# A change to a kernel

A Trainium2 kernel in Tile for eight cores. Each change is traced through the code before it is run; then its result is given, and at the end why.

## The inputs

From the reference program:

~~~python
kernel_name = 'mk_hybrid_d1_jaxref_r8_a6402f'
~~~

The reference program's inputs, by name, type and shape, before any split over the cores:

~~~text
L0_attn_a_x: bfloat16 [16, 512, 128]
L0_attn_a_w_in: bfloat16 [384, 128]
L0_attn_a_b_in: bfloat16 [384]
L0_attn_a_w_out: bfloat16 [128, 128]
L0_attn_a_b_out: bfloat16 [128]
L0_attn_b_Wqkv: bfloat16 [384, 128]
L0_attn_b_Wo: bfloat16 [128, 128]
L0_attn_b_log_xi: bfloat16 [16]
L0_attn_b_pi_gate_logit: bfloat16 [16]
L0_attn_b_e_gate_logit: bfloat16 [16]
L0_ffn_gate_w: bfloat16 [16, 128]
L0_ffn_Wg: bfloat16 [16, 256, 128]
L0_ffn_Wu: bfloat16 [16, 256, 128]
L0_ffn_Wd: bfloat16 [16, 128, 256]
L0_ffn_Ws_g: bfloat16 [256, 128]
L0_ffn_Ws_u: bfloat16 [256, 128]
L0_ffn_Ws_d: bfloat16 [128, 256]
~~~

## The kernel

This version passes the check below. Parts that the changes do not touch are left out, as marked.

~~~python
import math
import numpy as np
import concourse.bass as bass
import concourse.tile as tile
from concourse import mybir
F32 = mybir.dt.float32
BF = mybir.dt.bfloat16
HF = mybir.dt.float16
I32 = mybir.dt.int32
AF = mybir.ActivationFunctionType
OP = mybir.AluOpType
AX = mybir.AxisListType
NB = 2
H = 16
RS8 = 1.0 / math.sqrt(8.0)
NEG = -30000.0
BOUND = 60.0
MAGIC = 12582912.0
def input_shard_spec():
    return {"L0_attn_a_x": (("core_a", "core_b", "hbm"), None, None)}
def _consts():
    p = np.arange(128)
# ... lines 23 to 40 left out
def kernel(tc, ins, outs):
    nc = tc.nc
    V, A, G, T, S = nc.vector, nc.scalar, nc.gpsimd, nc.tensor, nc.sync
# ... lines 44 to 49 left out
    with es:
        cp = es.enter_context(tc.tile_pool(name="cp", bufs=1))
        wp = es.enter_context(tc.tile_pool(name="wp", bufs=2))
        pp = es.enter_context(tc.tile_pool(name="pp", bufs=2, space=bass.MemoryType.PSUM))
        def PW(name="W"):
            return pp.tile([128, 512], F32, name="pw", tag="W", bufs=3)
        def PWB():
            return pp.tile([128, 1024], HF, name="pwb", tag="W", bufs=3)
        def PS2():
            return pp.tile([128, 2, 512], F32, name="ps2", tag="S", bufs=2)
        PX = ins["L0_attn_a_x"]
        xs_all = cp.tile([128, NB, 128], BF, name="xs")
        S.dma_start(out=xs_all[:], in_=PX[:, :, :].rearrange("b (p r) d -> p b r d", r=4)[:, :, 0, :])
        xs = [xs_all[:, b:b + 1, :] for b in range(NB)]
        cf = cp.tile([128, cf_np.shape[1]], F32, name="cf")
        S.dma_start(out=cf[:], in_=cf_d[:, :])
        winT = cp.tile([128, 1, 384], BF, name="winT")
        S.dma_start_transpose(out=winT[:], in_=ins["L0_attn_a_w_in"][:, :])
        binb = cp.tile([128, 384], BF, name="binb")
        S.dma_start(out=binb[:], in_=ins["L0_attn_a_b_in"][:].unsqueeze(0).to_broadcast([128, 384]))
        cb = cp.tile([128, cb_np.shape[1]], HF, name="cb")
        S.dma_start(out=cb[:], in_=cb_d[:, :])
        gv = cp.tile([128, 3, 16], BF, name="gv")
        for i, nm in enumerate(["L0_attn_b_pi_gate_logit", "L0_attn_b_e_gate_logit", "L0_attn_b_log_xi"]):
            S.dma_start(out=gv[:, i, :], in_=ins[nm][:].unsqueeze(0).to_broadcast([128, 16]))
        woaT = cp.tile([128, 1, 128], BF, name="woaT")
        S.dma_start_transpose(out=woaT[:], in_=ins["L0_attn_a_w_out"][:, :])
        bout = cp.tile([1, 128], BF, name="bout")
        S.dma_start(out=bout[:], in_=ins["L0_attn_a_b_out"][:].unsqueeze(0))
        xb_all = cp.tile([128, NB, 4, 128], BF, name="xb")
        S.dma_start(out=xb_all[:], in_=PX[:, :, :].rearrange("b (j p) d -> p b j d", p=128))
        xb = [xb_all[:, b] for b in range(NB)]
        gwT = cp.tile([128, 1, 16], BF, name="gwT")
        S.dma_start_transpose(out=gwT[:], in_=ins["L0_ffn_gate_w"][:, :])
        wqkvT = cp.tile([128, 1, 384], BF, name="wqkvT")
        S.dma_start_transpose(out=wqkvT[:], in_=ins["L0_attn_b_Wqkv"][:, :])
        wobT = cp.tile([128, 1, 128], BF, name="wobT")
        S.dma_start_transpose(out=wobT[:], in_=ins["L0_attn_b_Wo"][:, :])
        wsg = cp.tile([128, 1, 256], BF, name="wsg")
        S.dma_start_transpose(out=wsg[:], in_=ins["L0_ffn_Ws_g"][:, :])
        wsu = cp.tile([128, 1, 256], BF, name="wsu")
        S.dma_start_transpose(out=wsu[:], in_=ins["L0_ffn_Ws_u"][:, :])
        wsd = cp.tile([128, 2, 128], BF, name="wsd")
        S.dma_start_transpose(out=wsd[:], in_=ins["L0_ffn_Ws_d"][:, :])
        wgT = cp.tile([128, 1, 4096], BF, name="wgT")
        S.dma_start_transpose(out=wgT[:], in_=ins["L0_ffn_Wg"][:, :, :].rearrange("e f d -> (e f) d"))
        wuT = cp.tile([128, 1, 4096], BF, name="wuT")
        S.dma_start_transpose(out=wuT[:], in_=ins["L0_ffn_Wu"][:, :, :].rearrange("e f d -> (e f) d"))
        wdT = cp.tile([128, 2, 2048], BF, name="wdT")
        S.dma_start_transpose(out=wdT[:], in_=ins["L0_ffn_Wd"][:, :, :].rearrange("e d f -> (e d) f"))
        o = 0
        def take(w):
            nonlocal o
            r = cb[:, o:o + w]
            o += w
            return r
# ... lines 106 to 119 left out
        zeros = cp.tile([1, 288], HF, name="zeros")
        G.memset(zeros[:], 0.0)
        QK, VA = [], []
        for b in range(NB):
            t = cp.tile([128, 4, 2, 16, 32], HF, name=f"QK{b}")
            V.memset(t[:].rearrange("p j c h r -> p (j c h r)"), 0.0)
            QK.append(t)
            v = cp.tile([128, 4, 16, 9], HF, name=f"VA{b}")
            G.memset(v[:], 1.0)
            VA.append(v)
        gw32 = cp.tile([128, 16], F32, name="gw32")
        G.tensor_copy(gw32[:], gwT[:, 0, :])
        win32 = cp.tile([128, 384], F32, name="win32")
        G.tensor_copy(win32[:], winT[:, 0, :])
        woa32 = cp.tile([128, 128], F32, name="woa32")
        G.tensor_copy(woa32[:], woaT[:, 0, :])
        def layernorm(x, nb, outb, out32=None):
            st = wp.tile([128, 4, 6], F32, name="st")
            mv = wp.tile([128, 4, 2], F32, name="mv")
            for j in range(nb):
                V.bn_stats(st[:, j, :], x[:, j, :])
            for j in range(nb):
                V.bn_aggr(mv[:, j, :], st[:, j, :])
            ve = wp.tile([128, 4], F32, name="ve")
            V.tensor_scalar(ve[:, 0:nb], mv[:, 0:nb, 1], 1e-5, None, op0=OP.add)
            rs = wp.tile([128, 4], F32, name="rs")
            G.tensor_tensor(rs[:, 0:nb], ve[:, 0:nb], mhalf[:, 0:nb], op=OP.pow)
            for j in range(nb):
                dst = out32 if out32 is not None else outb
                V.tensor_scalar(dst[:, j, :], x[:, j, :], mv[:, j, 0:1], rs[:, j:j + 1],
                                op0=OP.subtract, op1=OP.mult)
            if out32 is not None and outb is not None:
                G.tensor_copy(outb[:, 0:nb, :], out32[:, 0:nb, :])
        def attn_a(b):
            xn = wp.tile([128, 1, 128], F32, name="xna")
            layernorm(xs[b], 1, None, xn)
            pt = PW()
            T.transpose(pt[:, 0:128], xn[:, 0, :], identf)
            xnT = wp.tile([128, 128], F32, name="xnaT")
            V.tensor_copy(xnT[:], pt[:, 0:128])
            pq = PW()
            T.matmul(pq[:, 0:384], xnT[:], win32[:], start=True, stop=True)
            qkv = wp.tile([128, 48, 8], F32, name="qkva", bufs=1)
            V.tensor_tensor(qkv[:].rearrange("p h d -> p (h d)"), pq[:, 0:384], binb[:], op=OP.add)
            qk = wp.tile([128, 32, 32], HF, name="qka", bufs=1)
            G.memset(qk[:], 0.0)
            G.memset(qk[:, 16:32, 24:25], 1.0)
            V.tensor_copy(qk[:, :, 0:8], qkv[:, 0:32, :])
            V.tensor_tensor(qk[:, 0:16, 8:16], qkv[:, 0:16, :], qk[:, 0:16, 0:8], op=OP.subtract)
            V.tensor_tensor(qk[:, 16:32, 16:24], qkv[:, 16:32, :], qk[:, 16:32, 0:8], op=OP.subtract)
            G.tensor_copy(qk[:, 0:16, 16:24], qk[:, 0:16, 0:8])
            G.tensor_copy(qk[:, 16:32, 8:16], qk[:, 16:32, 0:8])
            va = wp.tile([128, 16, 17], HF, name="vaa")
            G.memset(va[:, :, 16:17], 1.0)
            V.tensor_copy(va[:, :, 0:8], qkv[:, 32:48, :])
            V.tensor_tensor(va[:, :, 8:16], qkv[:, 32:48, :], va[:, :, 0:8], op=OP.subtract)
            ptq = PWB()
            for g in range(8):
                T.transpose(ptq[:, 128 * g:128 * g + 128], qk[:, 4 * g:4 * g + 4, :], ident)
            qkT = wp.tile([128, 8, 128], HF, name="qkaT", bufs=1)
            V.tensor_copy(qkT[:], ptq[:].rearrange("p (a b) -> p a b", b=128))
            def QT(h, sg_):
                return qkT[32 * (h % 4):32 * (h % 4) + 24, h // 4, 64 * sg_:64 * sg_ + 64]
            def KT(h, sg_):
                return qkT[32 * (h % 4):32 * (h % 4) + 24, 4 + h // 4, 64 * sg_:64 * sg_ + 64]
            mx = wp.tile([128, 4, 4], F32, name="mxa")
            for t2 in range(2):
                s1 = PS2()
                s1v = s1[:, :, 0:256].rearrange("p a (g k) -> p a g k", k=64)
                for g in range(4):
                    for a in range(2):
# ... lines 191 to 194 left out
                for a in range(2):
                    T.matmul(s1v[:, a], ident, mqa.unsqueeze(1).to_broadcast([128, 4, 64]), start=False, stop=True,
                             skip_group_check=True)
                V.tensor_reduce(out=mx[:, 2 * t2:2 * t2 + 2, :], in_=s1v, axis=AX.X, op=OP.max)
            V.tensor_scalar(qk[:, 0:16, 24].rearrange("p (g a) -> p a g", a=4), mx[:], -1.0, None, op0=OP.mult)
            ptq2 = PWB()
            for g in range(4):
                T.transpose(ptq2[:, 128 * g:128 * g + 128], qk[:, 4 * g:4 * g + 4, :], ident)
            qT2 = wp.tile([128, 4, 128], HF, name="qaT2")
            V.tensor_copy(qT2[:], ptq2[:, 0:512].rearrange("p (a b) -> p a b", b=128))
            pT = wp.tile([128, 4, 4, 64], HF, name="pTa")
            for t2 in range(2):
                s2 = PS2()
                s2v = s2[:, :, 0:256].rearrange("p a (g k) -> p a g k", k=64)
                for g in range(4):
                    for a in range(2):
                        r0 = 32 * (2 * t2 + a)
                        for sg_ in range(2):
                            sl = slice(64 * sg_, 64 * sg_ + 64)
                            T.matmul(s2v[sl, a, g, :], qkT[r0:r0 + 25, 4 + g, sl], qT2[r0:r0 + 25, g, sl],
                                     start=(g == 0), stop=False, skip_group_check=True)
                for a in range(2):
                    T.matmul(s2v[:, a], ident, mka.unsqueeze(1).to_broadcast([128, 4, 64]), start=False, stop=True,
                             skip_group_check=True)
                A.activation(out=pT[:, 2 * t2:2 * t2 + 2], in_=s2v, func=AF.Exp, scale=RS8)
            po = PW()
            pov = po[:, 0:272].rearrange("p (h d) -> p h d", d=17)
            for h in range(H):
                for sg_ in range(2):
                    sl = slice(64 * sg_, 64 * sg_ + 64)
                    T.matmul(pov[sl, h, :], pT[sl, h % 4, h // 4, :], va[sl, h, :], start=True, stop=True,
                             skip_group_check=True)
            rc = wp.tile([128, 16], F32, name="rca")
            V.reciprocal(rc[:], pov[:, :, 16])
            ol = wp.tile([128, 16, 8], F32, name="ola")
            V.tensor_copy(ol[:], pov[:, :, 8:16])
            on = wp.tile([128, 16, 8], F32, name="ona")
            V.tensor_tensor(on[:], pov[:, :, 0:8], ol[:], op=OP.add)
            V.tensor_tensor(on[:], on[:], rc[:].unsqueeze(2).to_broadcast([128, 16, 8]), op=OP.mult)
            pot = PW()
            T.transpose(pot[:, 0:128], on[:].rearrange("p h d -> p (h d)"), identf)
            oT = wp.tile([128, 128, 4], F32, name="oTa", bufs=1)
            G.memset(oT[:], 0.0)
            V.tensor_copy(oT[:, :, 0], pot[:, 0:128])
            oTf = oT[:].rearrange("p s r -> p (s r)")
            pr = PW()
            for j in range(4):
                js = slice(128 * j, 128 * j + 128)
                T.matmul(pr[:, js], oTf[:, js], woa32[:], start=True, stop=False)
                T.matmul(pr[:, js], ind[0:1, js], bout[:], start=False, stop=True)
            x1 = wp.tile([128, 4, 128], F32, name="x1", tag=f"x1_{b}", bufs=1)
            V.tensor_tensor(x1[:], pr[:].rearrange("p (j d) -> p j d", d=128), xb[b], op=OP.add)
            return x1
        def ffn(b, x, li, y=None):
            h32 = wp.tile([128, 4, 128], F32, name="h32", bufs=1)
            hb = wp.tile([128, 4, 128], HF, name="hb")
            layernorm(x, 4, hb, h32)
            pt = PW()
            for j in range(4):
                T.transpose(pt[:, 128 * j:128 * j + 128], h32[:, j, :], identf)
            hT32 = wp.tile([128, 512], F32, name="hT32", bufs=1)
            A.copy(hT32[:], pt[:])
            hT = wp.tile([128, 512], HF, name="hT")
            V.tensor_copy(hT[:], pt[:])
            pl = PW()
            lg = pl[:, 0:64].rearrange("p (j e) -> p j e", e=16)
            for j in range(4):
                T.matmul(lg[:, j, :], hT32[:, 128 * j:128 * j + 128], gw32[:], start=True, stop=True)
            mx = wp.tile([128, 4], F32, name="mxg")
            V.tensor_reduce(out=mx[:], in_=lg, axis=AX.X, op=OP.max)
            lm = wp.tile([128, 4, 16], F32, name="lm")
            V.tensor_tensor(lm[:], lg, mx[:].unsqueeze(2).to_broadcast([128, 4, 16]), op=OP.subtract)
            ex = wp.tile([128, 4, 16], F32, name="ex")
            A.activation(out=ex[:], in_=lm[:], func=AF.Exp)
            sm = wp.tile([128, 4], F32, name="smg")
            V.tensor_reduce(out=sm[:], in_=ex[:], axis=AX.X, op=OP.add)
            rc = wp.tile([128, 4], F32, name="rcg")
            V.reciprocal(rc[:], sm[:])
            sc = wp.tile([128, 2, 2, 16], F32, name="sc")
            V.tensor_tensor(sc[:].rearrange("p b a e -> p a b e"), ex[:].rearrange("p (a b) e -> p a b e", b=2),
                            rc[:].rearrange("p (a b) -> p a b", b=2).unsqueeze(3).to_broadcast([128, 2, 2, 16]),
                            op=OP.mult)
            scb = wp.tile([128, 2, 2, 16], HF, name="scb")
            G.tensor_copy(scb[:], sc[:])
            ps = PW()
            for par in range(2):
                T.transpose(ps[0:32, 128 * par:128 * par + 128], sc[:, par].rearrange("p a e -> p (a e)"), identf)
            scT = wp.tile([32, 256], F32, name="scT")
            V.tensor_copy(scT[:], ps[0:32, 0:256])
            top = wp.tile([32, 64], F32, name="top")
            wk = wp.tile([32, 256], F32, name="wk")
            cur = scT
            for r in range(8):
                V.max(top[:, 8 * r:8 * r + 8], cur[:])
                if r < 7:
                    V.match_replace(wk[:], top[:, 8 * r:8 * r + 8], cur[:], -1e30)
                    cur = wk
            tsw = wp.tile([32, 64], F32, name="tsw")
            V.stream_shuffle(tsw[:], top[:], [(i + 16) % 32 for i in range(32)])
            tm = wp.tile([32, 64], F32, name="tm")
            V.tensor_tensor(tm[:], top[:], tsw[:, ::-1], op=OP.max)
            thr = wp.tile([32, 1], F32, name="thr")
            V.tensor_reduce(out=thr[:], in_=tm[:], axis=AX.X, op=OP.min)
            msk = wp.tile([32, 256], HF, name="msk")
            V.tensor_scalar(msk[:], scT[:], thr[:], None, op0=OP.is_ge)
            pm = PWB()
            for par in range(2):
                T.transpose(pm[:, 32 * par:32 * par + 32], msk[:, 128 * par:128 * par + 128], ident[0:32, 0:32])
            mt = wp.tile([128, 2, 2, 16], HF, name="mt")
# ... lines 304 to 310 left out
                         start=(i == 0), stop=False, skip_group_check=True)
            T.matmul(pc[:, 0:64], tri, mt[:].rearrange("p a b e -> p (a b e)"), start=False, stop=True,
                     skip_group_check=True)
            pmk = wp.tile([128, 4, 16, 2], HF, name="pmk")
            V.tensor_tensor(pmk[:], pos.unsqueeze(3).to_broadcast([128, 4, 16, 2]),
                            mtv.unsqueeze(3).to_broadcast([128, 4, 16, 2]), op=OP.mult)
            sel = wp.tile([128, 4, 16, 64], HF, name="sel")
            for j in range(4):
                V.tensor_tensor(sel[:, j].rearrange("p e (s t) -> p e s t", t=2), iota1,
                                pmk[:, j].unsqueeze(2).to_broadcast([128, 16, 32, 2]), op=OP.is_equal)
            self_ = sel[:].rearrange("p j e s -> p j (e s)")
            xg = wp.tile([128, 16, 64], HF, name="xg")
            for n in range(2):
                pg = PW()
                for j in range(4):
                    T.matmul(pg[:], hb[:, j, :], self_[:, j, 512 * n:512 * n + 512], start=(j == 0), stop=(j == 3))
                dst = xg[:, 8 * n:8 * n + 8, :].rearrange("p e s -> p (e s)")
                src = pg[:]
                if n == 0:
                    V.tensor_copy(dst, src)
                else:
                    A.copy(dst, src)
            pwt = PW()
            wv = pwt[:, 0:16].rearrange("p (q e) -> p q e", e=2)
            for q in range(8):
                for j in range(4):
                    T.matmul(wv[:, q, :], self_[:, j, 128 * q:128 * q + 128],
                             scb[:, j % 2, j // 2, 2 * q:2 * q + 2], start=(j == 0), stop=(j == 3), skip_group_check=True)
            wsl = wp.tile([128, 8], F32, name="wsl")
            V.tensor_copy(wsl[0:64, :], wv[0:64, :, 0])
            V.tensor_copy(wsl[64:128, :], wv[64:128, :, 1])
            selT = wp.tile([128, 8, 512], HF, name="selT")
            for q2 in range(4):
                ptb = PWB()
                for qq in range(2):
                    q = 2 * q2 + qq
                    for j in range(4):
# ... lines 348 to 351 left out
                    V.tensor_copy(dst, ptb[:])
                else:
                    A.copy(dst, ptb[:])
            hs = wp.tile([128, 2, 512], HF, name="hs")
            gl = wp.tile([128, 512], HF, name="gls")
            for f in range(2):
                gu = PS2()
                T.matmul(gu[:, 0, :], wsg[:, 0, 128 * f:128 * f + 128], hT[:], start=True, stop=True)
                T.matmul(gu[:, 1, :], wsu[:, 0, 128 * f:128 * f + 128], hT[:], start=True, stop=True)
                gl = wp.tile([128, 512], HF, name="gls")
                A.activation(out=gl[:], in_=gu[:, 0, :], func=AF.Gelu)
                V.tensor_tensor(hs[:, f, :], gl[:], gu[:, 1, :], op=OP.mult)
            eo = wp.tile([128, 8, 128], HF, name="eo")
            for e4 in range(4):
                gu = PS2()
                g4 = gu[:, 0, :].rearrange("p (e f s) -> p e f s", f=2, s=64)
                u4 = gu[:, 1, :].rearrange("p (e f s) -> p e f s", f=2, s=64)
                for ee in range(4):
# ... lines 370 to 376 left out
                gl = wp.tile([128, 512], HF, name="gle")
                A.activation(out=gl[:], in_=gu[:, 0, :], func=AF.Gelu)
                he = wp.tile([128, 4, 2, 64], HF, name="he")
# ... lines 380 to 387 left out
                                 skip_group_check=True)
                V.tensor_tensor(eo[:, 2 * e4:2 * e4 + 2, :], pe_[:, 0:256].rearrange("p (q d) -> p q d", d=128),
                                wsl[:, 2 * e4:2 * e4 + 2].unsqueeze(2).to_broadcast([128, 2, 128]), op=OP.mult)
            po = PW()
            for j in range(4):
                js = slice(128 * j, 128 * j + 128)
                for f in range(2):
# ... lines 395 to 397 left out
            if y is None:
                y = wp.tile([128, 4, 128], F32, name="xf", tag=f"xf{li}_{b}", bufs=1)
            V.tensor_tensor(y[:], po[:].rearrange("p (j d) -> p j d", d=128), x[:], op=OP.add)
            return y
        def make_qT(b):
            qT = []
            for g in range(4):
                ptb = PWB()
                for c in range(2):
                    for j in range(4):
                        T.transpose(ptb[:, 512 * c + 128 * j:512 * c + 128 * j + 128],
                                    QK[b][:, j, c, 4 * g:4 * g + 4, :], ident)
                t = wp.tile([128, 2, 512], HF, name="qkT", tag=f"qkT{g}")
                V.tensor_copy(t[:].rearrange("p c t -> p (c t)"), ptb[:])
                qT.append(t)
            return qT
        def attn_b(b, x):
            xn = wp.tile([128, 4, 128], HF, name="xnb")
            layernorm(x, 4, xn)
            pt = PWB()
            for j in range(4):
                T.transpose(pt[:, 128 * j:128 * j + 128], xn[:, j, :], ident)
            xnT = wp.tile([128, 512], HF, name="xnbT")
            V.tensor_copy(xnT[:], pt[:, 0:512])
            qk, va = QK[b], VA[b]
            tcv = tcos[:].rearrange("p (j g) -> p j g", j=4)
            tsv = tsin[:].rearrange("p (j g) t -> p j g t", j=4)
            for j in range(4):
                pq = PW()
                T.matmul(pq[:, 0:384], xnT[:, 128 * j:128 * j + 128], wqkvT[:, 0, :], start=True, stop=True)
                t1 = wp.tile([128, 2, 64, 2], F32, name="t1")
                t2 = wp.tile([128, 2, 64, 2], F32, name="t2")
                for c in range(2):
                    pv = pq[:, 128 * c:128 * c + 128].rearrange("p (g t) -> p g t", t=2)
                    V.tensor_tensor(t1[:, c], pv, tcv[:, j, :].unsqueeze(2).to_broadcast([128, 64, 2]), op=OP.mult)
                    V.tensor_tensor(t2[:, c], pv[:, :, ::-1], tsv[:, j], op=OP.mult)
                G.tensor_tensor(qk[:, j, :, :, 0:8],
                                t1[:].rearrange("p c (h f) t -> p c h (f t)", h=16),
                                t2[:].rearrange("p c (h f) t -> p c h (f t)", h=16), op=OP.add)
                A.copy(va[:, j, :, 0:8], pq[:, 256:384].rearrange("p (h d) -> p h d", d=8))
            n2 = wp.tile([128, 4, 2, 16], F32, name="n2", bufs=1)
            for j in range(4):
                sq = wp.tile([128, 2, 16, 8], F32, name="sq", bufs=1)
                G.tensor_tensor(sq[:], qk[:, j, :, :, 0:8], qk[:, j, :, :, 0:8], op=OP.mult)
                V.tensor_reduce(out=n2[:, j].rearrange("p c h -> p (c h)"),
                                in_=sq[:].rearrange("p c h d -> p (c h) d"), axis=AX.X, op=OP.add)
            V.tensor_scalar(n2[:], n2[:], 1e-12, None, op0=OP.max)
            n1 = wp.tile([128, 16], F32, name="n1")
            V.tensor_reduce(out=n1[:], in_=n2[:, :, 1, :].rearrange("p j h -> p h j"), axis=AX.X, op=OP.max)
            pn = PW()
            T.transpose(pn[0:16, 0:128], n1[:], identf)
            km = wp.tile([16, 1], F32, name="km")
            V.tensor_reduce(out=km[:], in_=pn[0:16, 0:128], axis=AX.X, op=OP.max)
            dg = wp.tile([16, 16], F32, name="dg")
            V.tensor_scalar(dg[:], identf[0:16, 0:16], km[:], None, op0=OP.mult)
            pf = PW()
            T.matmul(pf[:, 0:16], onesf[0:16, :], dg[:], start=True, stop=True)
            qk2 = wp.tile([128, 4, 16], F32, name="qk2")
            V.tensor_tensor(qk2[:], n2[:, :, 0, :], pf[:, 0:16].unsqueeze(1).to_broadcast([128, 4, 16]), op=OP.mult)
            A.activation(out=qk2[:], in_=qk2[:], func=AF.Ln)
            A.activation(out=qk2[:], in_=qk2[:], func=AF.Exp, scale=0.5)
            V.tensor_scalar(qk2[:], qk2[:], -1.0, BOUND * math.sqrt(8.0), op0=OP.mult, op1=OP.add)
            V.tensor_scalar(qk[:, :, 0, :, 12], qk2[:], 0.0, None, op0=OP.min)
            qT = make_qT(b)
            on = wp.tile([128, 4, 16, 8], HF, name="onb")
            rmin = wp.tile([128, 2], F32, name="rmin")
            for hf in range(2):
                po = pp.tile([128, 4, 8, 9], F32, name="po", tag="O", bufs=1)
                T.matmul(po[:], zeros[0:1, 0:128], zeros[0:1, 0:288], start=True, stop=False, skip_group_check=True)
                for hp in range(4):
                    for kbs in ((0,), (1,), (2, 3)):
                        ps = PS2()
                        offs = {}
                        n = 0
                        for kb in kbs:
                            offs[kb] = n
                            n += 512 - 128 * kb
                        for kb in kbs:
# ... lines 476 to 480 left out
                            for i in range(2):
                                h = 8 * hf + 2 * hp + i
                                r0 = 32 * (h % 4)
                                t = qT[h // 4]
                                T.matmul(ps[:, i, c0:c0 + w], t[r0:r0 + 13, 1, 128 * kb:128 * kb + 128],
                                         t[r0:r0 + 13, 0, 128 * kb:512], start=False, stop=True,
                                         skip_group_check=True)
                        pT = wp.tile([128, 2, 512], BF, name="pTb", bufs=4)
                        A.activation(out=pT[:, :, 0:n], in_=ps[:, :, 0:n], func=AF.Exp, scale=RS8)
                        for i in range(2):
                            h = 8 * hf + 2 * hp + i
                            for kb in kbs:
                                for qb in range(kb, 4):
                                    c0 = offs[kb] + 128 * (qb - kb)
                                    T.matmul(po[:, qb, h % 8, :], pT[:, i, c0:c0 + 128], va[:, kb, h, :],
                                             start=False, stop=(kb == qb), skip_group_check=True)
                V.tensor_reduce(out=rmin[:, hf:hf + 1], in_=po[:, :, :, 8], axis=AX.XY, op=OP.min)
                rc = wp.tile([128, 4, 8], F32, name="rcb")
                V.reciprocal(rc[:], po[:, :, :, 8])
                for j in range(4):
                    V.tensor_tensor(on[:, j, 8 * hf:8 * hf + 8, :], po[:, j, :, 0:8],
                                    rc[:, j, :].unsqueeze(2).to_broadcast([128, 8, 8]), op=OP.mult)
            V.tensor_scalar(bad[:, 2 * b:2 * b + 2], rmin[:], 1e-27, None, op0=OP.is_lt)
            return out_b(b, x, on)
        def out_b(b, x, on):
            ptb = PWB()
            for j in range(4):
                T.transpose(ptb[:, 128 * j:128 * j + 128], on[:, j].rearrange("p h d -> p (h d)"), ident)
            oT = wp.tile([128, 512], HF, name="oTb")
            V.tensor_copy(oT[:], ptb[:, 0:512])
            pr = PW()
            for j in range(4):
                js = slice(128 * j, 128 * j + 128)
                T.matmul(pr[:, js], oT[:, js], wobT[:, 0, :], start=True, stop=True)
            x3 = wp.tile([128, 4, 128], F32, name="x3", tag=f"x1_{b}", bufs=1)
            V.tensor_tensor(x3[:], pr[:].rearrange("p (j d) -> p j d", d=128), x[:], op=OP.add)
            return x3
        def attn_b_slow(b, x):
            qT = make_qT(b)
            va = VA[b]
            on = wp.tile([128, 4, 16, 8], HF, name="onb")
            for h in range(H):
                r0 = 32 * (h % 4)
                t = qT[h // 4]
                for qb in range(4):
                    nk = 128 * (qb + 1)
                    ps = PW()
                    T.matmul(ps[:, nk - 128:nk], ident, mk_qk, start=True, stop=False, skip_group_check=True)
                    T.matmul(ps[:, 0:nk], t[r0:r0 + 12, 0, 128 * qb:128 * qb + 128], t[r0:r0 + 12, 1, 0:nk],
                             start=False, stop=True, skip_group_check=True)
                    mx = wp.tile([128, 1], F32, name="mxs")
                    V.tensor_reduce(out=mx[:], in_=ps[:, 0:nk], axis=AX.X, op=OP.max)
                    nm = wp.tile([128, 1], F32, name="nms")
                    V.tensor_scalar(nm[:], mx[:], -RS8, None, op0=OP.mult)
                    pe_ = wp.tile([128, 512], HF, name="pes", bufs=1)
                    A.activation(out=pe_[:, 0:nk], in_=ps[:, 0:nk], func=AF.Exp, scale=RS8, bias=nm[:])
                    ptb = PWB()
                    for kb in range(qb + 1):
                        T.transpose(ptb[:, 128 * kb:128 * kb + 128], pe_[:, 128 * kb:128 * kb + 128], ident)
                    pts = wp.tile([128, 512], HF, name="pts", bufs=1)
                    V.tensor_copy(pts[:, 0:nk], ptb[:, 0:nk])
                    po = PW()
                    for kb in range(qb + 1):
                        T.matmul(po[:, 0:9], pts[:, 128 * kb:128 * kb + 128], va[:, kb, h, :],
                                 start=(kb == 0), stop=(kb == qb))
                    rc = wp.tile([128, 1], F32, name="rcs")
                    V.reciprocal(rc[:], po[:, 8:9])
                    V.tensor_scalar(on[:, qb, h, :], po[:, 0:8], rc[:], None, op0=OP.mult)
            return out_b(b, x, on)
        x1 = [attn_a(b) for b in range(NB)]
        ge = cp.tile([128, 3, 16], F32, name="ge")
        A.activation(out=ge[:], in_=gv[:], func=AF.Exp, scale=-1.0)
        sg = cp.tile([128, 2, 16], F32, name="sg")
        V.tensor_scalar(sg[:], ge[:, 0:2, :], 1.0, None, op0=OP.add)
        sgr = cp.tile([128, 2, 16], F32, name="sgr")
        V.reciprocal(sgr[:], sg[:])
        cdec = cp.tile([128, 16], F32, name="cdec")
        V.tensor_tensor(cdec[:], sgr[:, 1, :], ge[:, 2, :], op=OP.mult)
        V.tensor_scalar(cdec[:], cdec[:], math.sqrt(8.0), None, op0=OP.mult)
        chi = cp.tile([128, 16], HF, name="chi")
        V.tensor_copy(chi[:], cdec[:])
        clo = cp.tile([128, 16], HF, name="clo")
        V.tensor_tensor(clo[:], cdec[:], chi[:], op=OP.subtract)
        th = cp.tile([128, 4, 16, 4], F32, name="th")
# ... lines 565 to 568 left out
        nn = cp.tile([128, 256], F32, name="nn")
        V.tensor_scalar(nn[:], thf, 1.0 / (2 * math.pi), MAGIC, op0=OP.mult, op1=OP.add)
        V.tensor_scalar(nn[:], nn[:], MAGIC, None, op0=OP.subtract)
        rr = cp.tile([128, 256], F32, name="rr")
# ... lines 573 to 575 left out
        ra = cp.tile([128, 256], F32, name="ra")
        V.scalar_tensor_tensor(ra[:], rr[:], -1.0, rr[:], op0=OP.mult, op1=OP.min)
        V.tensor_scalar(ra[:], ra[:], math.pi / 2, None, op0=OP.add)
        tcos = cp.tile([128, 256], F32, name="tcos")
        A.activation(out=tcos[:], in_=ra[:], func=AF.Sin)
        tsin = cp.tile([128, 256, 2], F32, name="tsin")
        A.activation(out=tsin[:, :, 1], in_=rr[:], func=AF.Sin)
        V.tensor_scalar(tsin[:, :, 0], tsin[:, :, 1], -1.0, None, op0=OP.mult)
        def aug(b):
            t = QK[b]
            for r, src in ((8, chi), (9, clo)):
                G.tensor_copy(t[:, :, 0, :, r], src[:].unsqueeze(1).to_broadcast([128, 4, 16]))
                G.tensor_scalar(t[:, :, 1, :, r + 2], src[:].unsqueeze(1).to_broadcast([128, 4, 16]), -1.0, None,
                                op0=OP.mult)
                G.tensor_copy(t[:, :, 0, :, r + 2], posc.unsqueeze(2).to_broadcast([128, 4, 16]))
                G.tensor_copy(t[:, :, 1, :, r], posc.unsqueeze(2).to_broadcast([128, 4, 16]))
            G.memset(t[:, :, 1, :, 12], 1.0)
        for b in range(NB):
            aug(b)
        bad = cp.tile([128, 4], F32, name="bad")
        x2, x3, x4 = [None] * 2, [None] * 2, [None] * 2
        for b in range(NB):
            x4[b] = cp.tile([128, 4, 128], BF, name=f"x4_{b}")
        x2[0] = ffn(0, x1[0], 0)
        x3[0] = attn_b(0, x2[0])
        x2[1] = ffn(1, x1[1], 0)
        x3[1] = attn_b(1, x2[1])
        ffn(0, x3[0], 1, x4[0])
        ffn(1, x3[1], 1, x4[1])
        pb = PW()
        T.matmul(pb[0:1, 0:4], onesf[:, 0:1], bad[:], start=True, stop=True)
        fl = wp.tile([1, 1], F32, name="fl")
        V.tensor_reduce(out=fl[:], in_=pb[0:1, 0:4], axis=AX.X, op=OP.add)
        fi = wp.tile([1, 1], I32, name="fi")
        V.tensor_copy(fi[:], fl[:])
        nbad = nc.values_load(fi[0:1, 0:1], engines=(mybir.EngineType.Activation, mybir.EngineType.PE,
                                                     mybir.EngineType.DVE, mybir.EngineType.Pool),
                              min_val=0, max_val=512)
        with tc.If(nbad > 0):
            for b in range(NB):
                ffn(b, attn_b_slow(b, x2[b]), 1, x4[b])
        ov = out[:, :, :].rearrange("(r b) (j p) d -> b p r j d", b=2, p=128)
        for b in range(NB):
            ev = QK[b][:].rearrange("p j c h r -> p (j c h r)").rearrange("p (r f) -> p r f", r=8).bitcast(BF)
            mine = x4[b][:].rearrange("p j d -> p (j d)")
            with tc.collective(replica_groups=[list(range(8))], shared_outs=[ev], sems=1) as cc:
                (recv,) = cc.sems
# ... lines 623 to 627 left out
~~~

## The check

Each version is built for the chip and then run in the instruction-level simulator with its race detector on. The run must end, and the outputs must be finite and agree with the reference within bounds. A version can fail by a data race, a semaphore race, a deadlock, NaN or inf, wrong values, a read of memory that it has not written, or a refusal by the build. The simulator fills memory that was never written with NaN and refuses most reads of bytes that still belong to an earlier tile. Tile gives a tile its slot at its first write; tiles of one tag take their slots in the order in which the code first writes them, while other ready work may be reordered; a deadlock over slots is found when the kernel is built. The race detector takes semaphore waits and drains, with what follows from them, as order. Queue order serves between TensorE's matmuls and transposes, except in the row-tile case below; on another engine it does not order a compute instruction's write after an earlier compute instruction's read, whatever the distance. It also counts as data races, when nothing orders them, two engines on one PSUM bank and 32-partition quadrant, reads included; two matmuls from different row tiles of one tiling mode into one bank and quadrant; and two Pool instructions in which different Q7 cores both read or both write the same 16 partitions, the cores being counted from each operand's start partition. A wait on an engine's compute instruction covers its earlier compute instructions. Most reads of SBUF or PSUM bytes last written under another tensor's name are refused, padding included.

## Change 1, to the kernel above

~~~diff
--- before.py
+++ after.py
@@ -155,10 +155,12 @@
             layernorm(xs[b], 1, None, xn)
             pt = PW()
             T.transpose(pt[:, 0:128], xn[:, 0, :], identf)
+            yield
             xnT = wp.tile([128, 128], F32, name="xnaT")
             V.tensor_copy(xnT[:], pt[:, 0:128])
             pq = PW()
             T.matmul(pq[:, 0:384], xnT[:], win32[:], start=True, stop=True)
+            yield
             qkv = wp.tile([128, 48, 8], F32, name="qkva", bufs=1)
             V.tensor_tensor(qkv[:].rearrange("p h d -> p (h d)"), pq[:, 0:384], binb[:], op=OP.add)
             qk = wp.tile([128, 32, 32], HF, name="qka", bufs=1)
@@ -173,6 +175,7 @@
             G.memset(va[:, :, 16:17], 1.0)
             V.tensor_copy(va[:, :, 0:8], qkv[:, 32:48, :])
             V.tensor_tensor(va[:, :, 8:16], qkv[:, 32:48, :], va[:, :, 0:8], op=OP.subtract)
+            yield
             ptq = PWB()
             for g in range(8):
                 T.transpose(ptq[:, 128 * g:128 * g + 128], qk[:, 4 * g:4 * g + 4, :], ident)
@@ -184,6 +187,7 @@
                 return qkT[32 * (h % 4):32 * (h % 4) + 24, 4 + h // 4, 64 * sg_:64 * sg_ + 64]
             mx = wp.tile([128, 4, 4], F32, name="mxa")
             for t2 in range(2):
+                yield
                 s1 = PS2()
                 s1v = s1[:, :, 0:256].rearrange("p a (g k) -> p a g k", k=64)
                 for g in range(4):
@@ -197,6 +201,7 @@
                              skip_group_check=True)
                 V.tensor_reduce(out=mx[:, 2 * t2:2 * t2 + 2, :], in_=s1v, axis=AX.X, op=OP.max)
             V.tensor_scalar(qk[:, 0:16, 24].rearrange("p (g a) -> p a g", a=4), mx[:], -1.0, None, op0=OP.mult)
+            yield
             ptq2 = PWB()
             for g in range(4):
                 T.transpose(ptq2[:, 128 * g:128 * g + 128], qk[:, 4 * g:4 * g + 4, :], ident)
@@ -204,6 +209,7 @@
             V.tensor_copy(qT2[:], ptq2[:, 0:512].rearrange("p (a b) -> p a b", b=128))
             pT = wp.tile([128, 4, 4, 64], HF, name="pTa")
             for t2 in range(2):
+                yield
                 s2 = PS2()
                 s2v = s2[:, :, 0:256].rearrange("p a (g k) -> p a g k", k=64)
                 for g in range(4):
@@ -217,6 +223,7 @@
                     T.matmul(s2v[:, a], ident, mka.unsqueeze(1).to_broadcast([128, 4, 64]), start=False, stop=True,
                              skip_group_check=True)
                 A.activation(out=pT[:, 2 * t2:2 * t2 + 2], in_=s2v, func=AF.Exp, scale=RS8)
+            yield
             po = PW()
             pov = po[:, 0:272].rearrange("p (h d) -> p h d", d=17)
             for h in range(H):
@@ -231,6 +238,7 @@
             on = wp.tile([128, 16, 8], F32, name="ona")
             V.tensor_tensor(on[:], pov[:, :, 0:8], ol[:], op=OP.add)
             V.tensor_tensor(on[:], on[:], rc[:].unsqueeze(2).to_broadcast([128, 16, 8]), op=OP.mult)
+            yield
             pot = PW()
             T.transpose(pot[:, 0:128], on[:].rearrange("p h d -> p (h d)"), identf)
             oT = wp.tile([128, 128, 4], F32, name="oTa", bufs=1)
@@ -242,9 +250,9 @@
                 js = slice(128 * j, 128 * j + 128)
                 T.matmul(pr[:, js], oTf[:, js], woa32[:], start=True, stop=False)
                 T.matmul(pr[:, js], ind[0:1, js], bout[:], start=False, stop=True)
-            x1 = wp.tile([128, 4, 128], F32, name="x1", tag=f"x1_{b}", bufs=1)
-            V.tensor_tensor(x1[:], pr[:].rearrange("p (j d) -> p j d", d=128), xb[b], op=OP.add)
-            return x1
+            y = wp.tile([128, 4, 128], F32, name="x1", tag=f"x1_{b}", bufs=1)
+            V.tensor_tensor(y[:], pr[:].rearrange("p (j d) -> p j d", d=128), xb[b], op=OP.add)
+            x1[b] = y
         def ffn(b, x, li, y=None):
             h32 = wp.tile([128, 4, 128], F32, name="h32", bufs=1)
             hb = wp.tile([128, 4, 128], HF, name="hb")
@@ -256,6 +264,7 @@
             A.copy(hT32[:], pt[:])
             hT = wp.tile([128, 512], HF, name="hT")
             V.tensor_copy(hT[:], pt[:])
+            yield
             pl = PW()
             lg = pl[:, 0:64].rearrange("p (j e) -> p j e", e=16)
             for j in range(4):
@@ -276,6 +285,7 @@
                             op=OP.mult)
             scb = wp.tile([128, 2, 2, 16], HF, name="scb")
             G.tensor_copy(scb[:], sc[:])
+            yield
             ps = PW()
             for par in range(2):
                 T.transpose(ps[0:32, 128 * par:128 * par + 128], sc[:, par].rearrange("p a e -> p (a e)"), identf)
@@ -285,10 +295,12 @@
             wk = wp.tile([32, 256], F32, name="wk")
             cur = scT
             for r in range(8):
+                yield
                 V.max(top[:, 8 * r:8 * r + 8], cur[:])
                 if r < 7:
                     V.match_replace(wk[:], top[:, 8 * r:8 * r + 8], cur[:], -1e30)
                     cur = wk
+            yield
             tsw = wp.tile([32, 64], F32, name="tsw")
             V.stream_shuffle(tsw[:], top[:], [(i + 16) % 32 for i in range(32)])
             tm = wp.tile([32, 64], F32, name="tm")
@@ -297,6 +309,7 @@
             V.tensor_reduce(out=thr[:], in_=tm[:], axis=AX.X, op=OP.min)
             msk = wp.tile([32, 256], HF, name="msk")
             V.tensor_scalar(msk[:], scT[:], thr[:], None, op0=OP.is_ge)
+            yield
             pm = PWB()
             for par in range(2):
                 T.transpose(pm[:, 32 * par:32 * par + 32], msk[:, 128 * par:128 * par + 128], ident[0:32, 0:32])
@@ -311,16 +324,19 @@
                          start=(i == 0), stop=False, skip_group_check=True)
             T.matmul(pc[:, 0:64], tri, mt[:].rearrange("p a b e -> p (a b e)"), start=False, stop=True,
                      skip_group_check=True)
+            yield
             pmk = wp.tile([128, 4, 16, 2], HF, name="pmk")
             V.tensor_tensor(pmk[:], pos.unsqueeze(3).to_broadcast([128, 4, 16, 2]),
                             mtv.unsqueeze(3).to_broadcast([128, 4, 16, 2]), op=OP.mult)
             sel = wp.tile([128, 4, 16, 64], HF, name="sel")
             for j in range(4):
+                yield
                 V.tensor_tensor(sel[:, j].rearrange("p e (s t) -> p e s t", t=2), iota1,
                                 pmk[:, j].unsqueeze(2).to_broadcast([128, 16, 32, 2]), op=OP.is_equal)
             self_ = sel[:].rearrange("p j e s -> p j (e s)")
             xg = wp.tile([128, 16, 64], HF, name="xg")
             for n in range(2):
+                yield
                 pg = PW()
                 for j in range(4):
                     T.matmul(pg[:], hb[:, j, :], self_[:, j, 512 * n:512 * n + 512], start=(j == 0), stop=(j == 3))
@@ -330,6 +346,7 @@
                     V.tensor_copy(dst, src)
                 else:
                     A.copy(dst, src)
+            yield
             pwt = PW()
             wv = pwt[:, 0:16].rearrange("p (q e) -> p q e", e=2)
             for q in range(8):
@@ -341,6 +358,7 @@
             V.tensor_copy(wsl[64:128, :], wv[64:128, :, 1])
             selT = wp.tile([128, 8, 512], HF, name="selT")
             for q2 in range(4):
+                yield
                 ptb = PWB()
                 for qq in range(2):
                     q = 2 * q2 + qq
@@ -352,9 +370,11 @@
                     V.tensor_copy(dst, ptb[:])
                 else:
                     A.copy(dst, ptb[:])
+            yield "front"
             hs = wp.tile([128, 2, 512], HF, name="hs")
             gl = wp.tile([128, 512], HF, name="gls")
             for f in range(2):
+                yield
                 gu = PS2()
                 T.matmul(gu[:, 0, :], wsg[:, 0, 128 * f:128 * f + 128], hT[:], start=True, stop=True)
                 T.matmul(gu[:, 1, :], wsu[:, 0, 128 * f:128 * f + 128], hT[:], start=True, stop=True)
@@ -363,6 +383,7 @@
                 V.tensor_tensor(hs[:, f, :], gl[:], gu[:, 1, :], op=OP.mult)
             eo = wp.tile([128, 8, 128], HF, name="eo")
             for e4 in range(4):
+                yield
                 gu = PS2()
                 g4 = gu[:, 0, :].rearrange("p (e f s) -> p e f s", f=2, s=64)
                 u4 = gu[:, 1, :].rearrange("p (e f s) -> p e f s", f=2, s=64)
@@ -388,6 +409,7 @@
                                  skip_group_check=True)
                 V.tensor_tensor(eo[:, 2 * e4:2 * e4 + 2, :], pe_[:, 0:256].rearrange("p (q d) -> p q d", d=128),
                                 wsl[:, 2 * e4:2 * e4 + 2].unsqueeze(2).to_broadcast([128, 2, 128]), op=OP.mult)
+            yield
             po = PW()
             for j in range(4):
                 js = slice(128 * j, 128 * j + 128)
@@ -398,7 +420,8 @@
             if y is None:
                 y = wp.tile([128, 4, 128], F32, name="xf", tag=f"xf{li}_{b}", bufs=1)
             V.tensor_tensor(y[:], po[:].rearrange("p (j d) -> p j d", d=128), x[:], op=OP.add)
-            return y
+            if li == 0:
+                x2[b] = y
         def make_qT(b):
             qT = []
             for g in range(4):
@@ -417,14 +440,20 @@
             pt = PWB()
             for j in range(4):
                 T.transpose(pt[:, 128 * j:128 * j + 128], xn[:, j, :], ident)
+            yield
             xnT = wp.tile([128, 512], HF, name="xnbT")
             V.tensor_copy(xnT[:], pt[:, 0:512])
             qk, va = QK[b], VA[b]
+            n2 = wp.tile([128, 4, 2, 16], F32, name="n2", bufs=1)
             tcv = tcos[:].rearrange("p (j g) -> p j g", j=4)
             tsv = tsin[:].rearrange("p (j g) t -> p j g t", j=4)
             for j in range(4):
+                yield
                 pq = PW()
                 T.matmul(pq[:, 0:384], xnT[:, 128 * j:128 * j + 128], wqkvT[:, 0, :], start=True, stop=True)
+                sq = wp.tile([128, 32, 8], F32, name="sq")
+                A.activation(out=sq[:].rearrange("p h d -> p (h d)"), in_=pq[:, 0:256], func=AF.Square)
+                V.tensor_reduce(out=n2[:, j].rearrange("p c h -> p (c h)"), in_=sq[:], axis=AX.X, op=OP.add)
                 t1 = wp.tile([128, 2, 64, 2], F32, name="t1")
                 t2 = wp.tile([128, 2, 64, 2], F32, name="t2")
                 for c in range(2):
@@ -435,13 +464,7 @@
                                 t1[:].rearrange("p c (h f) t -> p c h (f t)", h=16),
                                 t2[:].rearrange("p c (h f) t -> p c h (f t)", h=16), op=OP.add)
                 A.copy(va[:, j, :, 0:8], pq[:, 256:384].rearrange("p (h d) -> p h d", d=8))
-            n2 = wp.tile([128, 4, 2, 16], F32, name="n2", bufs=1)
-            for j in range(4):
-                sq = wp.tile([128, 2, 16, 8], F32, name="sq", bufs=1)
-                G.tensor_tensor(sq[:], qk[:, j, :, :, 0:8], qk[:, j, :, :, 0:8], op=OP.mult)
-                V.tensor_reduce(out=n2[:, j].rearrange("p c h -> p (c h)"),
-                                in_=sq[:].rearrange("p c h d -> p (c h) d"), axis=AX.X, op=OP.add)
-            V.tensor_scalar(n2[:], n2[:], 1e-12, None, op0=OP.max)
+            yield
             n1 = wp.tile([128, 16], F32, name="n1")
             V.tensor_reduce(out=n1[:], in_=n2[:, :, 1, :].rearrange("p j h -> p h j"), axis=AX.X, op=OP.max)
             pn = PW()
@@ -454,11 +477,12 @@
             T.matmul(pf[:, 0:16], onesf[0:16, :], dg[:], start=True, stop=True)
             qk2 = wp.tile([128, 4, 16], F32, name="qk2")
             V.tensor_tensor(qk2[:], n2[:, :, 0, :], pf[:, 0:16].unsqueeze(1).to_broadcast([128, 4, 16]), op=OP.mult)
-            A.activation(out=qk2[:], in_=qk2[:], func=AF.Ln)
-            A.activation(out=qk2[:], in_=qk2[:], func=AF.Exp, scale=0.5)
-            V.tensor_scalar(qk2[:], qk2[:], -1.0, BOUND * math.sqrt(8.0), op0=OP.mult, op1=OP.add)
-            V.tensor_scalar(qk[:, :, 0, :, 12], qk2[:], 0.0, None, op0=OP.min)
+            bd = BOUND * math.sqrt(8.0)
+            V.tensor_scalar(qk2[:], qk2[:], -0.5 / bd, 0.5 * bd, op0=OP.mult, op1=OP.add)
+            V.tensor_scalar(qk[:, :, 0, :, 12], qk2[:], 0.0, -60000.0, op0=OP.min, op1=OP.max)
+            yield
             qT = make_qT(b)
+            yield "qT"
             on = wp.tile([128, 4, 16, 8], HF, name="onb")
             rmin = wp.tile([128, 2], F32, name="rmin")
             for hf in range(2):
@@ -466,6 +490,7 @@
                 T.matmul(po[:], zeros[0:1, 0:128], zeros[0:1, 0:288], start=True, stop=False, skip_group_check=True)
                 for hp in range(4):
                     for kbs in ((0,), (1,), (2, 3)):
+                        yield
                         ps = PS2()
                         offs = {}
                         n = 0
@@ -500,8 +525,9 @@
                 for j in range(4):
                     V.tensor_tensor(on[:, j, 8 * hf:8 * hf + 8, :], po[:, j, :, 0:8],
                                     rc[:, j, :].unsqueeze(2).to_broadcast([128, 8, 8]), op=OP.mult)
+            yield
             V.tensor_scalar(bad[:, 2 * b:2 * b + 2], rmin[:], 1e-27, None, op0=OP.is_lt)
-            return out_b(b, x, on)
+            x3[b] = out_b(b, x, on)
         def out_b(b, x, on):
             ptb = PWB()
             for j in range(4):
@@ -547,7 +573,22 @@
                     V.reciprocal(rc[:], po[:, 8:9])
                     V.tensor_scalar(on[:, qb, h, :], po[:, 0:8], rc[:], None, op0=OP.mult)
             return out_b(b, x, on)
-        x1 = [attn_a(b) for b in range(NB)]
+        def part(g, mark=None):
+            for m in g:
+                if mark is not None and m == mark:
+                    return
+                yield
+        def drive(*ps):
+            live = [[g, 0, n] for g, n in ps]
+            while live:
+                q = min(live, key=lambda t: t[1] / t[2])
+                try:
+                    next(q[0])
+                    q[1] += 1
+                except StopIteration:
+                    live.remove(q)
+        x1, x2, x3, x4 = [None] * 2, [None] * 2, [None] * 2, [None] * 2
+        drive((attn_a(0), 10), (attn_a(1), 10))
         ge = cp.tile([128, 3, 16], F32, name="ge")
         A.activation(out=ge[:], in_=gv[:], func=AF.Exp, scale=-1.0)
         sg = cp.tile([128, 2, 16], F32, name="sg")
@@ -593,15 +634,20 @@
         for b in range(NB):
             aug(b)
         bad = cp.tile([128, 4], F32, name="bad")
-        x2, x3, x4 = [None] * 2, [None] * 2, [None] * 2
         for b in range(NB):
             x4[b] = cp.tile([128, 4, 128], BF, name=f"x4_{b}")
-        x2[0] = ffn(0, x1[0], 0)
-        x3[0] = attn_b(0, x2[0])
-        x2[1] = ffn(1, x1[1], 0)
-        x3[1] = attn_b(1, x2[1])
-        ffn(0, x3[0], 1, x4[0])
-        ffn(1, x3[1], 1, x4[1])
+        f0, f1 = ffn(0, x1[0], 0), ffn(1, x1[1], 0)
+        drive((part(f0, "front"), 24))
+        drive((f0, 7), (part(f1, "front"), 20))
+        b0 = attn_b(0, x2[0])
+        drive((f1, 8), (part(b0, "qT"), 8))
+        b1 = attn_b(1, x2[1])
+        drive((b0, 25), (part(b1, "qT"), 25))
+        g0 = ffn(0, x3[0], 1, x4[0])
+        drive((b1, 25), (part(g0, "front"), 24))
+        g1 = ffn(1, x3[1], 1, x4[1])
+        drive((g0, 7), (part(g1, "front"), 20))
+        drive((g1, 7))
         pb = PW()
         T.matmul(pb[0:1, 0:4], onesf[:, 0:1], bad[:], start=True, stop=True)
         fl = wp.tile([1, 1], F32, name="fl")
@@ -613,7 +659,7 @@
                               min_val=0, max_val=512)
         with tc.If(nbad > 0):
             for b in range(NB):
-                ffn(b, attn_b_slow(b, x2[b]), 1, x4[b])
+                drive((ffn(b, attn_b_slow(b, x2[b]), 1, x4[b]), 1))
         ov = out[:, :, :].rearrange("(r b) (j p) d -> b p r j d", b=2, p=128)
         for b in range(NB):
             ev = QK[b][:].rearrange("p j c h r -> p (j c h r)").rearrange("p (r f) -> p r f", r=8).bitcast(BF)
~~~

### Trace

1. Hunks, in order.
 - attn_a: `yield` statements cut it into segments. No tile line changes its `bufs`. Among its tags are `qkva`, `qka`, `qkaT`, `oTa` (one buffer each), `W` (three) and `S` (two). The end now stores `x1[b] = y`.
 - ffn: yields, a `"front"` mark before `hs`, and `x2[b] = y` for li 0.
 - attn_b: yields and a `"qT"` mark. `n2` is now built in the projection loop from `AF.Square` of `pq[:, 0:256]` through `sq` [128, 32, 8] F32. The old Pool squares, the 1e-12 floor, Ln and Exp go. A linear bound with a clamp at -60000 replaces them. The result goes to `x3[b]`.
 - `part` and `drive` are new. `drive` runs two attn_a side by side and overlaps ffn with attn_b.
 - The `tc.If` body drives ffn as a generator.
 - Lines 191 to 194 of attn_a (the first score matmuls), `_consts` and others are left out. The verdict does not lean on their details beyond the printed tiles.

2. Order made by `drive((attn_a(0), 10), (attn_a(1), 10))`. `min` takes the lowest count/10, the first entry on a tie. Trip 1 runs generator 0 to its first yield (count 1, key 0.1). Trip 2 runs generator 1 (key 0.0). Trip 3 runs generator 0 again. So the code order is strictly alternating: seg0(0), seg0(1), seg1(0), seg1(1), and so on.
 The segments are:
 - seg0: `xn`, `pt`;
 - seg1: `xnT`, `pq`;
 - seg2: `qkv`, `qk`, `va`;
 - seg3: `ptq`, `qkT`;
 - seg4: `s1` for t2=0;
 - seg5: `s1` for t2=1, and the write of `qk[:, 0:16, 24]`;
 - seg6: `ptq2`, `qT2`, `pT`;
 - seg7 and seg8: `s2` for t2=0 and 1;
 - seg9: `po` to `on`;
 - seg10: the rest.
 Python builds this without error. Each generator yields 10 times and ends on the eleventh call.

3. Tag `W`, three slots, first trips. The order of first writes is pt(0), pt(1), pq(0), pq(1), ptq(0), ptq(1), ptq2(0), ptq2(1), and so on. Is three slots short? pt(0) is freed by its copy to `xnT`, pq(0) by the add into `qkv`. Each reader needs only its own chain, so the count alone does not block. What matters next is which SBUF tiles the writers read.

4. Tag `qkva`, one slot. qkv(1) is first written by `V.tensor_tensor(qkv[:]...` in seg2(1). The last reader of qkv(0) is the `va[:, :, 8:16]` subtract in seg2(0), already earlier in code order. That closes.

5. Tag `qka`, one slot: `qk = wp.tile([128, 32, 32], HF, name="qka", bufs=1)`. qk(1) is first written by `G.memset(qk[:], 0.0)` in seg2(1). When is qk(0) released? Its accessors are:
 - the seg2(0) writes;
 - the seg3(0) transposes;
 - `V.tensor_scalar(qk[:, 0:16, 24]...` at the end of seg5(0);
 - `T.transpose(ptq2[:, 128 * g:128 * g + 128], qk[:, 4 * g:4 * g + 4, :], ident)` in seg6(0).
 So the slot stays with qk(0) until ptq2(0) has been written. In the version before, the whole of attn_a(0) preceded attn_a(1), and this release came first. Now seg2(1) precedes seg6(0).

6. Can other ready work simply go ahead: seg3(0) to seg6(0) while the memset of qk(1) waits? seg3(0) can: ptq(0) precedes ptq(1) on `W`. seg6(0) needs ptq2(0), a `W` tile. The next `W` tile in code order after ptq(0) is ptq(1), written by `T.transpose(ptq[...], qk[:, 4 * g:4 * g + 4, :], ident)` in seg3(1), which reads qk(1). Tiles of one tag are first written in code order, so ptq2(0) cannot be written before ptq(1). The cycle is:
 - ptq(1) needs qk(1) written;
 - qk(1) needs the one `qka` slot, held by qk(0);
 - qk(0) is released only after the transposes into ptq2(0);
 - ptq2(0) must follow ptq(1) on `W`.
 No schedule opens this loop. A free `W` slot does not help, because the order, not the count, binds ptq2(0).

7. Is a second, independent loop present on `qkaT`, also `bufs=1`? qkT(1) is first written by the copy in seg3(1). qkT(0) is read as keys up to `T.matmul(s2v[sl, a, g, :], qkT[r0:r0 + 25, 4 + g, sl]...` with t2=1 in seg8(0). On tag `S` the order is s1(0) t2=0, s1(1) t2=0, s1(0) t2=1, s1(1) t2=1, s2(0) t2=0, and so on. The operands of the s1 score matmuls fall in the lines left out, though `QT` and `KT` are defined over `qkT` just above them. If they read qkT(1), s1(1) waits for seg8(0), whose s2(0) must follow s1(1) on `S`: the same shape. This one leans on unseen lines. Step 6 does not.

8. Other one-slot tags. `oTa`: oT(0) is last read in seg10(0), before seg10(1) writes oT(1), so it is in order. `h32` and `hT32`: h32 ends in the first segment and hT32 at the `lg` matmuls of the second. `drive((f0, 7), (part(f1, "front"), 20))` starts f1 after f0's front, so both are free. `n2`: its last read is the `qk2` product before the `"qT"` mark. b1 starts once b0 has passed that mark, so this closes. `O`: b1 is stopped before its first `po` until b0 has ended, because the mark comes first.

9. Values in attn_b. Is the norm of unrotated q, k right? The rotation uses cos and ±sin per pair and keeps each norm, so `n2` matches up to rounding. With X = |q|²·max|k|² and bd = 60·√8, the new entry is 0.5·bd − 0.5·X/bd. It is at most bd − √X by the arithmetic-geometric mean, so the bound is safe. The clamp stays inside fp16 range. Square reads PSUM and writes F32 SBUF on ScalarE, which the Trainium skill's PSUM page allows. X = 0 no longer meets a logarithm, so dropping the floor is harmless.

10. Names. `x1` to `x4` are created before the first `drive`, and `x2[0]` is filled when f0 ends, before `attn_b(0, x2[0])` is called. The `If` body has `li` = 1, so it leaves `x2` alone. Nothing here fails.

11. Weighing. The `qka`/`W` cycle of steps 5 and 6 rests on printed lines and holds on every schedule; the possible `qkaT`/`S` loop is of the same kind. No fault of another kind was found to come sooner. The forecast is that the build's scheduler reports a deadlock over slots in the interleaved attn_a, before any simulation.

Verdict before the run: it deadlocks (chance of passing: 4 in 100).

### Result

The version deadlocked.

~~~text
concourse.bass_interp.DeadlockException: Deadlock detected!
Tile po_1786 (needed by I-1787, InstMatmult from kernel.py::490) is waiting for a slot of tag 'O' of pool 'pp' (bufs=1); all of that tag's slots are held by po_1460.
Tile qka_205 (needed by I-206, InstMemset from kernel.py::167) is waiting for a slot of tag 'qka' (without tag= or offset=, a tile's tag is its name) of pool 'wp' (bufs=1); all of that tag's slots are held by qka_191.
Tile oTa_517 (needed by I-518, InstMemset from kernel.py::245) is waiting for a slot of tag 'oTa' (without tag= or offset=, a tile's tag is its name) of pool 'wp' (bufs=1); all of that tag's slots are held by oTa_501.
If the tiles on a line above must be live at the same time, raise bufs= for their tag or give some of them another tag.
Core 0, ins I-207, InstMemset from kernel.py::168 deadlocked waiting for instruction I-206, InstMemset from kernel.py::167 to complete in instruction I-207
Core 0, ins I-208, InstTensorCopy from kernel.py::169 deadlocked waiting for instruction I-206, InstMemset from kernel.py::167 to complete in instruction I-208
Core 0, ins I-209, InstTensorTensor from kernel.py::170 deadlocked waiting for instruction I-206, InstMemset from kernel.py::167 to complete in instruction I-209
Core 0, ins I-209, InstTensorTensor from kernel.py::170 deadlocked waiting for instruction I-208, InstTensorCopy from kernel.py::169 to complete in instruction I-209
Core 0, ins I-210, InstTensorTensor from kernel.py::171 deadlocked waiting for instruction I-206, InstMemset from kernel.py::167 to complete in instruction I-210
Core 0, ins I-210, InstTensorTensor from kernel.py::171 deadlocked waiting for instruction I-208, InstTensorCopy from kernel.py::169 to complete in instruction I-210
Core 0, ins I-211, InstTensorCopy from kernel.py::172 deadlocked waiting for instruction I-206, InstMemset from kernel.py::167 to complete in instruction I-211
[cut]
~~~

## Trying a fix

Steps 5 and 6: `qka_205` is qk(1), its holder `qka_191` is qk(0). The `po` and `oTa` waits lie downstream. Step 7's `qkT` loop is likely real too. Both tags need two slots; `pTb`'s four equal-sized slots, idle during attn_a, supply them without new SBUF.

~~~diff
--- before.py
+++ after.py
@@ -164,5 +164,5 @@
             qkv = wp.tile([128, 48, 8], F32, name="qkva", bufs=1)
             V.tensor_tensor(qkv[:].rearrange("p h d -> p (h d)"), pq[:, 0:384], binb[:], op=OP.add)
-            qk = wp.tile([128, 32, 32], HF, name="qka", bufs=1)
+            qk = wp.tile([128, 32, 32], HF, name="qka", tag="pTb", bufs=4)
             G.memset(qk[:], 0.0)
             G.memset(qk[:, 16:32, 24:25], 1.0)
@@ -180,5 +180,5 @@
             for g in range(8):
                 T.transpose(ptq[:, 128 * g:128 * g + 128], qk[:, 4 * g:4 * g + 4, :], ident)
-            qkT = wp.tile([128, 8, 128], HF, name="qkaT", bufs=1)
+            qkT = wp.tile([128, 8, 128], HF, name="qkaT", tag="pTb", bufs=4)
             V.tensor_copy(qkT[:], ptq[:].rearrange("p (a b) -> p a b", b=128))
             def QT(h, sg_):
~~~

The four attn_a tiles, `qk` and `qkT` for both batches, fill four slots of 2048 bytes, so neither batch waits for the other's release. The first later `pTb` tiles wait on attn_a, which needs nothing of theirs, and the SBUF total falls by 4096 bytes. `oTa`, `n2`, `O` and the `W` order close on recount. Left-out lines of ffn, or a race or value fault hidden by the deadlock, remain the risk. Chance of passing: 82 in 100.

The patched version passed the check.

The pass confirms that sharing the four `pTb` slots ends the deadlock, and that `oTa` and `O` could keep one slot each; the patched version was not run on a chip. The patch cures the fault and keeps the interleaving. "is likely real too" is weaker than the printed lines: the `s2v` matmul proves that loop. No run tested either hunk alone. The first `pTb` writes now wait for attn_a's releases. Dropping `bufs=1` from both tags is another place, for 4096 more bytes per partition than the failing version; it was not run.

## Why change 1 failed

The deciding rule is in the check's text: tiles of one tag are first written in code order, whatever slots are free. Before the change, `[attn_a(b) for b in range(NB)]` put all of batch 0 ahead of batch 1, so each one-slot tile was released before its successor was due.

Interleaved, this rule makes the `qka`/`W` cycle of steps 5 and 6, and it gives `qkaT` a second cycle in printed lines: batch 1's `s2` at t2=0 reads batch 1's `qkT`, while batch 0's `s2` at t2=1, later on `S`, still reads the old one.

On a chip. The build stops while the instructions are being ordered, so no program exists and nothing reaches a chip.

The trace in hindsight. The forecast was right, and steps 5 and 6 decided it. The message confirms the slot, though not the `W` link. Step 7 is false in "This one leans on unseen lines": the printed `s2v` matmul closes the `qkaT` cycle by itself. The patched version gives the four `qk` and `qkT` tiles four shared slots, so lacks both cycles. Recounted: 10 yields in attn_a, and the segments, hold. Step 8 found `oTa` and `O` ordered; the message lists both as waiting, and the patched version passes with one slot for each, so they were stalled work downstream. Step 9's values were not computed in the failing version; in the patched version the outputs agree with the reference within bounds. Of step 10, the Python had already run at least into attn_b, since the message names `po_1786`, and the patched version builds whole.

To carry over. When two instances of a code sequence are interleaved, check every tag they both use whose slots the earlier tiles can all hold, above all those with `bufs=1`: if the last use of each holder must follow, by data or by another tag's write order, work that depends on the tile still waiting for a slot, the slots deadlock.
